# A change to a kernel

A Trainium2 kernel in Tile for eight cores. Each change is traced through the code before it is run; then its result is given, and at the end why.

## The inputs

From the reference program:

~~~python
kernel_name = 'mk_xattn_ffn_d1_seqx_r4_cf50e4'
~~~

The reference program's inputs, by name, type and shape, before any split over the cores:

~~~text
x: bfloat16 [2, 1024, 256]
ctx_1024: bfloat16 [2, 77, 256]
mask_1xSxS2_ff0: bfloat16 [1, 1024, 77]
L0_xattn_kernel_q: bfloat16 [256, 256]
L0_xattn_bias_q: bfloat16 [256]
L0_xattn_kernel_k: bfloat16 [256, 256]
L0_xattn_bias_k: bfloat16 [256]
L0_xattn_kernel_v: bfloat16 [256, 256]
L0_xattn_bias_v: bfloat16 [256]
L0_ffn_gate_w: bfloat16 [256, 32]
L0_ffn_shared_gate_w: bfloat16 [256, 512]
L0_ffn_shared_up_w: bfloat16 [256, 512]
L0_ffn_shared_down_w: bfloat16 [512, 256]
L0_ffn_routed_gate_w: bfloat16 [32, 256, 512]
L0_ffn_routed_up_w: bfloat16 [32, 256, 512]
L0_ffn_routed_down_w: bfloat16 [32, 512, 256]
~~~

## The kernel

This version passes the check below.

~~~python
import concourse.bass as bass
import concourse.tile as tile
from concourse import mybir
BF = mybir.dt.bfloat16
F16 = mybir.dt.float16
F32 = mybir.dt.float32
MD = mybir.dt.float32r
I32 = mybir.dt.int32
U32 = mybir.dt.uint32
ALU = mybir.AluOpType
ACT = mybir.ActivationFunctionType
AX = mybir.AxisListType
DRAM = bass.MemoryType.DRAM
PSUM = bass.MemoryType.PSUM
EIGHT = ("core_a", "core_b", "hbm")
FOUR = ("core_b", "hbm")
GROUP = [list(range(8))]
NOV = 2
NR = 4 + NOV
M128 = 1.5 * 2.0 ** 30
NKEY = 77
NK = 78
def input_shard_spec():
    return {
        "x": ("core_a", FOUR, None),
        "ctx_1024": ("core_a", None, None),
        "mask_1xSxS2_ff0": (None, FOUR, None),
        "L0_ffn_routed_gate_w": (EIGHT, None, None),
        "L0_ffn_routed_up_w": (EIGHT, None, None),
        "L0_ffn_routed_down_w": (EIGHT, None, None),
    }
def kernel(tc, ins, outs):
    nc = tc.nc
    V, S, G, PE, SP = nc.vector, nc.scalar, nc.gpsimd, nc.tensor, nc.sync
    out = outs[0]
    pidv = nc.vector.partition_id()
    with (
        tc.tile_pool(name="cst", bufs=1) as cst,
        tc.tile_pool(name="wk", bufs=1) as wk,
        tc.tile_pool(name="rot", bufs=2) as rot,
        tc.tile_pool(name="dram", bufs=1, space=DRAM) as dp,
        tc.tile_pool(name="ps", bufs=2, space=PSUM) as ps,
        tc.manual_schedule(),
    ):
        def load(eng, shape, src, name, pool=cst):
            t = pool.tile(shape, BF, name=name)
            eng.dma_start(out=t[:], in_=src)
            return t
        wq = load(SP, [128, 2, 256], ins["L0_xattn_kernel_q"][:].rearrange("(k p) d -> p k d", p=128), "wq")
        ctx = load(SP, [NKEY, 256], ins["ctx_1024"][0], "ctx")
        wkk = load(SP, [128, 2, 256], ins["L0_xattn_kernel_k"][:].rearrange("(k p) d -> p k d", p=128), "wkk")
        x = load(SP, [128, 2, 256], ins["x"][0].rearrange("(t p) f -> p t f", p=128), "x")
        wv = load(SP, [128, 2, 256], ins["L0_xattn_kernel_v"][:].rearrange("(k p) d -> p k d", p=128), "wv")
        bvr = load(SP, [1, 256], ins["L0_xattn_bias_v"][:].unsqueeze(0), "bvr")
        mask = load(SP, [128, 2, NKEY], ins["mask_1xSxS2_ff0"][0].rearrange("(t p) f -> p t f", p=128), "mask")
        gw = load(SP, [128, 2, 32], ins["L0_ffn_gate_w"][:].rearrange("(k p) e -> p k e", p=128), "gw")
        sg = load(SP, [128, 2, 512], ins["L0_ffn_shared_gate_w"][:].rearrange("(k p) i -> p k i", p=128), "sg")
        su = load(SP, [128, 2, 512], ins["L0_ffn_shared_up_w"][:].rearrange("(k p) i -> p k i", p=128), "su")
        sd = load(SP, [128, 4, 256], ins["L0_ffn_shared_down_w"][:].rearrange("(k p) i -> p k i", p=128), "sd")
        rg = cst.tile([128, 4, 2, 512], BF, name="rg")
        ru = cst.tile([128, 4, 2, 512], BF, name="ru")
        rd = cst.tile([128, 4, 4, 256], BF, name="rd")
        def routed_load(r, names="gud"):
            for n in names:
                dst, src, k = {"g": (rg, "L0_ffn_routed_gate_w", 2), "u": (ru, "L0_ffn_routed_up_w", 2),
                               "d": (rd, "L0_ffn_routed_down_w", 4)}[n]
                SP.dma_start(out=dst[:, r], in_=ins[src][r].rearrange("(k p) i -> p k i", p=128))
        routed_load(0)
        routed_load(1)
        tinyo = wk.tile([128, 2], F32, name="tinyo")
        tiny = wk.tile([128, 2], F32, name="tiny")
        V.memset(tiny[:], 0.0)
        S.activation(tinyo[:], tiny[:], ACT.Exp)
        onesb = cst.tile([128, 128], BF, name="onesb")
        V.memset(onesb[:], 1.0)
        V.tensor_copy(tiny[:, 0:1], onesb[:, bass.ds(pidv, 1)])
        ident = cst.tile([128, 128], BF, name="ident")
        G.affine_select(out=ident[:], in_=onesb[:], compare_op=ALU.is_equal, fill=0.0, base=0,
                        pattern=[[-1, 128]], channel_multiplier=1)
        bkc = load(G, [128, 2], ins["L0_xattn_bias_k"][:].rearrange("(k p) -> p k", p=128), "bkc")
        bq = load(G, [128, 2], ins["L0_xattn_bias_q"][:].rearrange("(k p) -> p k", p=128), "bq")
        bvc = load(G, [128, 2], ins["L0_xattn_bias_v"][:].rearrange("(k p) -> p k", p=128), "bvc")
        negc = cst.tile([128, 2], BF, name="negc")
        V.memset(negc[:], -1.0 / 256.0)
        mhalf = cst.tile([128, 2], F32, name="mhalf")
        V.memset(mhalf[:], -0.5)
        ctxT = wk.tile([128, 2, NK], BF, name="ctxT")
        V.memset(ctxT[:, :, NKEY:NK], 0.0)
        p = wk.tile([128, 2, NK], MD, name="p")
        V.memset(p[:].bitcast(F32)[:, :, NKEY:NK], 0.0)
        identf = cst.tile([128, 128], MD, name="identf")
        V.tensor_copy(identf[:], ident[:])
        ipi = cst.tile([128, 128], I32, name="ipi")
        G.iota(ipi[:], pattern=[[1, 128]], base=0, channel_multiplier=0)
        zerob = cst.tile([128, 128], BF, name="zerob")
        G.memset(zerob[:], 0.0)
        ntri = cst.tile([128, 128], BF, name="ntri")
        G.affine_select(out=ntri[:], in_=zerob[:], compare_op=ALU.is_gt, fill=-1.0, base=0,
                        pattern=[[1, 128]], channel_multiplier=-1)
        none = cst.tile([128, 128], BF, name="none")
        G.memset(none[:], -1.0)
        bkf = wk.tile([128, 2], F32, name="bkf")
        G.tensor_scalar(bkf[:], bkc[:], 1.0 / 16.0, None, op0=ALU.mult)
        tki = cst.tile([128, 16], I32, name="tki")
        G.iota(tki[:], pattern=[[128, 16]], base=0, channel_multiplier=1)
        m8 = cst.tile([128, 32, 8], F32, name="m8")
        iof = cst.tile([128, 32], F32, name="iof")
        tkf = cst.tile([128, 16], F32, name="tkf")
        iop = cst.tile([128, 128, 8], BF, name="iop")
        t1i = cst.tile([128, 8, 4], I32, name="t1i")
        t2i = cst.tile([128, 8, 4], I32, name="t2i")
        m4 = cst.tile([128, 8, 4], F32, name="m4")
        id4 = wk.tile([128, 4], F32, name="id4")
        xall = dp.tile([2048, 256], BF, name="xall")
        mall = wk.tile([128, 8, 36], F32, name="mall")
        sall = wk.tile([128, 8, 2], F32, name="sall")
        dall = dp.tile([NR * 1024, 256], BF, name="dall")
        fall = [wk.tile([128, 8, 256], BF, name=f"fall{t}") for t in range(2)]
        cc = tc.collective(replica_groups=GROUP, sems=5 + NR, shared_outs=[
            xall[:], mall[:], sall[:], dall[:], fall[0][:], fall[1][:]]).__enter__()
        sems = list(cc.sems)
        def bcast(dst, src, pattern, acquire):
            sem = sems.pop()
            inc = cc.remote_dma_broadcast_einops(dst, src, remote_sem=sem, repeat=pattern)
            cc.wait_inc(sem, inc, acquire=[acquire])
        def small(shape, dtype=F32, name="sm", tag="sm"):
            return ps.tile(shape, dtype, name=name, tag=tag)
        def fill(dst, n):
            for _ in range(n):
                PE.matmul(dst, lhsT=onesb[:, :dst.shape[0]], rhs=onesb[:, :dst.shape[-1]], start=True, stop=True)
        wps = small([128, 128], F32, "wps", tag="d")
        fill(wps[:], 17)
        wmp = small([128, 2], F32, "wmp", tag="g")
        for j in range(2):
            for k in range(2):
                PE.matmul(wmp[:, j:j + 1], lhsT=wq[:, k, j * 128:(j + 1) * 128], rhs=negc[:, 0:1],
                          start=k == 0, stop=k == 1)
        ctp = small([128, 2, 80], BF, "ctp")
        for k in range(2):
            PE.transpose(ctp[:, k, :NKEY], ctx[:, k * 128:(k + 1) * 128], ident[:NKEY, :NKEY])
        wqps = [small([128, 256], BF, "wqp", tag="ud"[j]) for j in range(2)]
        for j in range(2):
            for k in range(2):
                PE.transpose(wqps[j][:, k * 128:(k + 1) * 128], wq[:, k, j * 128:(j + 1) * 128], ident[:])
        wmn = wk.tile([128, 2], F32, name="wmn")
        wqT = wk.tile([128, 2, 256], MD, name="wqT")
        V.tensor_copy(wmn[:], wmp[:])
        S.copy(ctxT[:, :, :NKEY], ctp[:, :, :NKEY])
        S.activation(wqT[:, 0, :], wqps[0][:], ACT.Identity, bias=wmn[:, 0:1])
        V.tensor_scalar(wqT[:, 1, :], wqps[1][:], wmn[:, 1:2], None, op0=ALU.add)
        kpp = small([128, 2, NK], F32, "kpp", tag="g")
        for j in range(2):
            for k in range(2):
                PE.matmul(kpp[:, j, :], lhsT=wkk[:, k, j * 128:(j + 1) * 128], rhs=ctxT[:, k, :],
                          start=k == 0, stop=k == 1)
        xp = small([128, 2, 256], BF, "xp")
        Ap = small([128, 2, NK], F32, "Ap", tag="d")
        fill(Ap[:].rearrange("p a b -> p (a b)")[:, 0:128], 3)
        for k in range(2):
            for t in range(2):
                PE.transpose(xp[:, k, t * 128:(t + 1) * 128], x[:, t, k * 128:(k + 1) * 128], ident[:])
        st1 = wk.tile([128, 2, 6], F32, name="st1")
        mv1 = wk.tile([128, 2, 2], F32, name="mv1")
        xT = wk.tile([128, 2, 256], BF, name="xT")
        kpT = wk.tile([128, 2, NK], MD, name="kpT")
        S.activation(kpT[:, 0, :], kpp[:, 0, :], ACT.Identity, bias=bkf[:, 0:1], scale=1.0 / 16.0)
        V.tensor_scalar(kpT[:, 1, :], kpp[:, 1, :], 1.0 / 16.0, bkf[:, 1:2], op0=ALU.mult, op1=ALU.add)
        V.bn_stats(st1[:, 0, :], x[:, 0, :])
        V.bn_stats(st1[:, 1, :], x[:, 1, :])
        S.copy(xT[:], xp[:])
        for t in range(2):
            V.bn_aggr(mv1[:, t, :], st1[:, t, :])
        ve1 = wk.tile([128, 2], F32, name="ve1")
        V.tensor_scalar(ve1[:], mv1[:, :, 1], 1e-5, None, op0=ALU.add)
        bqb = wk.tile([128, 2, 128], MD, name="bqb")
        G.tensor_copy(bqb[:], bq[:].unsqueeze(2).to_broadcast([128, 2, 128]))
        bvf = wk.tile([128, 2], F32, name="bvf")
        G.tensor_copy(bvf[:], bvc[:])
        rstd1 = wk.tile([128, 2], F32, name="rstd1")
        G.tensor_tensor(rstd1[:], ve1[:], mhalf[:], op=ALU.pow)
        xc = wk.tile([128, 2, 256], F32, name="xc")
        for t in range(2):
            G.tensor_scalar(xc[:, t, :], x[:, t, :], mv1[:, t, 0:1], None, op0=ALU.subtract)
        G.tensor_scalar(iop[:], ipi[:].unsqueeze(2).to_broadcast([128, 128, 8]), -63.5, None, op0=ALU.add)
        G.memset(m8[:], 1.0)
        G.memset(m8[:, :, 0:1], 0.0)
        G.iota(t1i[:], pattern=[[128, 8], [1024, 4]], base=64, channel_multiplier=0)
        G.iota(t2i[:], pattern=[[128, 8], [0, 4]], base=3 * 1024 + 64, channel_multiplier=0)
        G.memset(m4[:], 1.0)
        G.memset(m4[:, :, 0:1], 0.0)
        for k in range(2):
            for j in range(2):
                PE.matmul(Ap[:, k, :], lhsT=wqT[:, j, k * 128:(k + 1) * 128], rhs=kpT[:, j, :],
                          start=j == 0, stop=j == 1)
        ccp = small([128, NK], F32, "ccp", tag="g")
        for j in range(2):
            PE.matmul(ccp[:], lhsT=bqb[:, j, :], rhs=kpT[:, j, :], start=j == 0, stop=j == 1)
        Ah = wk.tile([128, 2, NK], BF, name="Ah")
        Al = wk.tile([128, 2, NK], BF, name="Al")
        S.copy(Ah[:], Ap[:])
        V.tensor_tensor(Al[:], Ap[:], Ah[:], op=ALU.subtract)
        cm = wk.tile([128, 2, NKEY], F32, name="cm")
        V.tensor_tensor(cm[:], mask[:], ccp[:, :NKEY].unsqueeze(1).to_broadcast([128, 2, NKEY]), op=ALU.add)
        V.tensor_copy(iof[:], ipi[:, 0:32])
        V.tensor_copy(tkf[:], tki[:])
        V.tensor_copy(id4[:], iof[:, bass.ds(pidv * 4, 4)])
        vtp = small([128, 2, NK], F32, "vtp", tag="u")
        for j in range(2):
            for k in range(2):
                PE.matmul(vtp[:, j, :], lhsT=wv[:, k, j * 128:(j + 1) * 128], rhs=ctxT[:, k, :],
                          start=k == 0, stop=k == 1)
        vpT = wk.tile([128, 2, NK], MD, name="vpT")
        for j in range(2):
            S.activation(vpT[:, j, :], vtp[:, j, :], ACT.Identity, bias=bvf[:, j:j + 1])
        lgps = [small([128, NK], F32, "lgp") for t in range(2)]
        vpp = small([NK, 256], F32, "vpp", tag="g")
        fill(vpp[:, 0:128], 4)
        for t in range(2):
            for n, part in enumerate((Ah, Al)):
                for k in range(2):
                    PE.matmul(lgps[t][:], lhsT=xT[:, k, t * 128:(t + 1) * 128], rhs=part[:, k, :],
                              start=n == 0 and k == 0, stop=n == 1 and k == 1)
        gsp = small([128, 32], F32, "gsp", tag="d")
        for k in range(2):
            PE.matmul(gsp[:], lhsT=onesb[:], rhs=gw[:, k, :], start=k == 0, stop=k == 1)
        for k in range(2):
            PE.matmul(vpp[:], lhsT=ctxT[:, k, :], rhs=wv[:, k, :], start=k == 0, stop=False)
        PE.matmul(vpp[:], lhsT=onesb[:1, :NK], rhs=bvr[:], start=False, stop=True)
        psm = wk.tile([128, 2], F32, name="psm")
        lg = wk.tile([128, 2, NKEY], F32, name="lg")
        nmx = wk.tile([128, 2], F32, name="nmx")
        rsm = wk.tile([128, 2], F32, name="rsm")
        pT = wk.tile([NK, 2, 128], MD, name="pT")
        for t in range(2):
            V.scalar_tensor_tensor(lg[:, t, :], in0=lgps[t][:, :NKEY], scalar=rstd1[:, t:t + 1], in1=cm[:, t, :],
                                   op0=ALU.mult, op1=ALU.add)
            V.tensor_reduce(nmx[:, t:t + 1], lg[:, t, :], axis=AX.X, op=ALU.max, negate=True)
            S.activation(p[:, t, :NKEY], lg[:, t, :], ACT.Exp, bias=nmx[:, t:t + 1], scale=1.0,
                         accum_out=psm[:, t:t + 1])
        gc = wk.tile([128, 2, 32], MD, name="gc")
        gch = wk.tile([128, 2, 2, 32], BF, name="gch")
        for k in range(2):
            V.scalar_tensor_tensor(gc[:, k, :], in0=gsp[:], scalar=-1.0 / 256.0, in1=gw[:, k, :],
                                   op0=ALU.mult, op1=ALU.add)
        V.tensor_copy(gch[:, 0], gc[:].bitcast(F32))
        V.tensor_tensor(gch[:, 1], gc[:].bitcast(F32), gch[:, 0], op=ALU.subtract)
        vst = wk.tile([NK, 6], F32, name="vst")
        vmv = wk.tile([NK, 2], F32, name="vmv")
        vpx = wk.tile([NK, 258], MD, name="vpx")
        nvm = wk.tile([NK, 1], F32, name="nvm")
        ptps = [small([NK, 128], F32, "ptp", tag="du"[t]) for t in range(2)]
        fill(ptps[0][:], 8)
        PE.matmul(ptps[0][:], lhsT=p[:, 0, :], rhs=identf[:], start=True, stop=True)
        vgp = small([NK, 32], F32, "vgp", tag="g")
        for k in range(2):
            PE.matmul(vgp[:], lhsT=vpT[:, k, :], rhs=gc[:, k, :], start=k == 0, stop=k == 1)
        vgx = wk.tile([NK, 32], MD, name="vgx")
        S.copy(vgx[:], vgp[:])
        fill(ptps[1][:], 4)
        PE.matmul(ptps[1][:], lhsT=p[:, 1, :], rhs=identf[:], start=True, stop=True)
        xgp = small([128, 2, 32], F32, "xgp", tag="sm")
        for t in range(2):
            for n in range(2):
                for k in range(2):
                    PE.matmul(xgp[:, t, :], lhsT=xT[:, k, t * 128:(t + 1) * 128], rhs=gch[:, n, k, :],
                              start=n == 0 and k == 0, stop=n == 1 and k == 1)
        xg = wk.tile([128, 2, 32], F32, name="xg")
        S.copy(xg[:], xgp[:])
        rtps = [small([128, 32], F32, "rtp", tag=("u", "sm")[t]) for t in range(2)]
        rl = wk.tile([128, 2, 32], F32, name="rl")
        mx8 = wk.tile([128, 2, 8], F32, name="mx8")
        ix8 = wk.tile([128, 2, 8], U32, name="ix8")
        def router(t):
            V.scalar_tensor_tensor(rl[:, t, :], in0=rtps[t][:], scalar=rsm[:, t:t + 1], in1=xg[:, t, :],
                                   op0=ALU.mult, op1=ALU.add)
        V.reciprocal(rsm[:, 0:1], psm[:, 0:1])
        V.tensor_copy(pT[:, 0, :], ptps[0][:])
        V.bn_stats(vst[:], vpp[:])
        V.tensor_copy(pT[:, 1, :], ptps[1][:])
        V.reciprocal(rsm[:, 1:2], psm[:, 1:2])
        for t in range(2):
            fill(rtps[t][:], 8)
            PE.matmul(rtps[t][:], lhsT=pT[:, t, :], rhs=vgx[:], start=True, stop=True)
        V.bn_aggr(vmv[:], vst[:])
        router(0)
        V.tensor_scalar(nvm[:], vmv[:, 0:1], -1.0, None, op0=ALU.mult)
        S.activation(vpx[:, 0:256], vpp[:], ACT.Identity, bias=nvm[:, 0:1])
        V.max(mx8[:, 0, :], rl[:, 0, :])
        router(1)
        V.max_index(ix8[:, 0, :], mx8[:, 0, :], rl[:, 0, :])
        V.max(mx8[:, 1, :], rl[:, 1, :])
        V.tensor_copy(vpx[:, 256:258], vmv[:, 0:1].to_broadcast([NK, 2]))
        V.max_index(ix8[:, 1, :], mx8[:, 1, :], rl[:, 1, :])
        meta = wk.tile([128, 36], F32, name="meta")
        oh = wk.tile([128, 2, 32], BF, name="oh")
        V.tensor_copy(meta[:, 0:2], ix8[:, :, 0])
        V.tensor_tensor(oh[:], meta[:, 0:2].unsqueeze(2).to_broadcast([128, 2, 32]),
                        iof[:].unsqueeze(1).to_broadcast([128, 2, 32]), op=ALU.is_equal)
        ops_ = []
        fps3 = small([128, 128], F32, "fps3", tag="u")
        fill(fps3[:], 8)
        for t in range(2):
            op_ = small([128, 258], F32, "op_", tag="gd"[t])
            ops_.append(op_)
            PE.matmul(op_[:], lhsT=pT[:, t, :], rhs=vpx[:], start=True, stop=True)
        lrp = small([128, 3, 32], F32, "lrp", tag="u")
        PE.matmul(lrp[:, 0, :], lhsT=ntri[:], rhs=oh[:, 0, :], start=True, stop=False)
        PE.matmul(lrp[:, 0, :], lhsT=none[:], rhs=oh[:, 1, :], start=False, stop=True)
        PE.matmul(lrp[:, 1, :], lhsT=ntri[:], rhs=oh[:, 1, :], start=True, stop=True)
        PE.matmul(lrp[:, 2, :], lhsT=onesb[:], rhs=oh[:, 0, :], start=True, stop=False)
        PE.matmul(lrp[:, 2, :], lhsT=onesb[:], rhs=oh[:, 1, :], start=False, stop=True)
        fps = small([128, 128], F32, "fps")
        fill(fps[:], 68)
        x2 = wk.tile([128, 2, 256], F32, name="x2")
        x2b = wk.tile([128, 2, 256], BF, name="x2b")
        sq = wk.tile([128, 2, 256], BF, name="sq")
        vs2 = wk.tile([128, 2], F32, name="vs2")
        m2 = wk.tile([128, 2], F32, name="m2")
        def res2(t):
            V.scalar_tensor_tensor(x2[:, t, :], in0=ops_[t][:, 0:256], scalar=rsm[:, t:t + 1], in1=xc[:, t, :],
                                   op0=ALU.mult, op1=ALU.add)
            S.copy(x2b[:, t, :], x2[:, t, :])
        lrj = wk.tile([128, 2, 32], F32, name="lrj")
        V.scalar_tensor_tensor(lrj[:], in0=lrp[:, 0:2, :], scalar=-63.5, in1=oh[:], op0=ALU.add, op1=ALU.mult)
        V.tensor_reduce(meta[:, 2:4], lrj[:], axis=AX.X, op=ALU.add)
        S.copy(meta[:, 4:36], lrp[:, 2, :])
        bcast(mall[:], meta[:], "R p f -> S p R f", mall[:])
        for t in range(2):
            res2(t)
        bcast(xall[:].rearrange("(a p) f -> p a f", p=128), x2b[:], "R p a f -> S p (R a) f", xall[:])
        for t in range(2):
            S.activation(sq[:, t, :], x2[:, t, :], ACT.Square, accum_out=vs2[:, t:t + 1])
        ve2 = wk.tile([128, 2], F32, name="ve2")
        G.tensor_scalar(ve2[:], vs2[:], 1.0 / 256.0, 1e-5, op0=ALU.mult, op1=ALU.add)
        rstd2 = wk.tile([128, 2], F32, name="rstd2")
        G.tensor_tensor(rstd2[:], ve2[:], mhalf[:], op=ALU.pow)
        zz = wk.tile([128, 2], F32, name="zz")
        G.tensor_tensor(zz[:], mx8[:, :, 0], rstd2[:], op=ALU.mult)
        th = wk.tile([128, 2], F32, name="th")
        S.activation(th[:], zz[:], ACT.Tanh, scale=0.5)
        hb = [wk.tile([128, 256], BF, name="hb") for t in range(2)]
        S.activation(hb[0][:], x2[:, 0, :], ACT.Copy, scale=rstd2[:, 0:1])
        sc = wk.tile([128, 2], F32, name="sc")
        G.tensor_scalar(sc[:], th[:], 1.0, 0.5, op0=ALU.add, op1=ALU.mult)
        G.tensor_tensor(sc[:], sc[:], rstd2[:], op=ALU.mult)
        bcast(sall[:], sc[:], "R p f -> S p R f", sall[:])
        G.memset(rg[0:1, 2, 0, 0:1], 0.0)
        routed_load(2, "gu")
        S.activation(tinyo[:], hb[0][:, 0:2], ACT.Silu)
        cn4 = wk.tile([128, 4, 8], F32, name="cn4")
        oh4 = wk.tile([128, 8, 2, 4], F32, name="oh4")
        inc4 = wk.tile([128, 4, 8], F32, name="inc4")
        oh4f = oh4[:].rearrange("p c t e -> p (c t) e")
        w0 = wk.tile([128, 16, 4], F32, name="w0")
        r5 = wk.tile([128, 8, 2, 5], F32, name="r5")
        rk = wk.tile([128, 16], F32, name="rk")
        b128 = wk.tile([128, 16], F32, name="b128")
        pos = wk.tile([128, 16], BF, name="pos")
        PARTS = ((0, 6), (6, 12), (12, 16))
        A1 = [wk.tile([128, 128, b - a], BF, name=f"A1{a}") for a, b in PARTS]
        R0 = wk.tile([128, 16, 4], F16, name="R0")
        n4 = wk.tile([128, 4], F32, name="n4")
        v4 = wk.tile([128, 4], F32, name="v4")
        x4 = wk.tile([128, 4], F32, name="x4")
        c4 = wk.tile([128, 16, 4], F32, name="c4")
        co = wk.tile([128, 16], F32, name="co")
        M = wk.tile([128, 16, NR], F32, name="M")
        b4 = b128[:].unsqueeze(2).to_broadcast([128, 16, 4])
        V.tensor_copy(cn4[:], mall[:, :, bass.ds(pidv * 4 + 4, 4)].rearrange("p c e -> p e c"))
        G.tensor_copy(r5[:, :, :, 4], mall[:, :, 2:4])
        V.tensor_tensor(oh4[:], mall[:, :, 0:2].unsqueeze(3).to_broadcast([128, 8, 2, 4]),
                        id4[:].unsqueeze(1).unsqueeze(1).to_broadcast([128, 8, 2, 4]), op=ALU.is_equal)
        V.tensor_tensor_scan(inc4[:].rearrange("p e c -> p (e c)"), m8[:, 0:4, :].rearrange("p e c -> p (e c)"),
                             cn4[:].rearrange("p e c -> p (e c)"), 0.0, op0=ALU.mult, op1=ALU.add)
        V.tensor_tensor(w0[:], oh4f, tkf[:].unsqueeze(2).to_broadcast([128, 16, 4]), op=ALU.mult)
        V.tensor_tensor(r5[:, :, :, 0:4], inc4[:].rearrange("p e c -> p c e").unsqueeze(2).to_broadcast([128, 8, 2, 4]),
                        oh4[:], op=ALU.mult)
        V.tensor_scalar(n4[:], inc4[:, :, 7], -64.5, M128, op0=ALU.add, op1=ALU.add)
        V.tensor_reduce(rk[:], r5[:].rearrange("p c t e -> p (c t) e"), axis=AX.X, op=ALU.add)
        V.tensor_scalar(n4[:], n4[:], M128, 0.0, op0=ALU.subtract, op1=ALU.max)
        V.tensor_scalar(b128[:], rk[:], M128, M128, op0=ALU.add, op1=ALU.subtract)
        V.tensor_tensor_scan(v4[:], onesb[:, 0:4], n4[:], 0.0, op0=ALU.mult, op1=ALU.add)
        V.tensor_tensor(pos[:], rk[:], b128[:], op=ALU.subtract)
        V.scalar_tensor_tensor(R0[:], in0=b4, scalar=0.0, in1=w0[:], op0=ALU.is_equal, op1=ALU.mult)
        for (a, b), A in zip(PARTS, A1):
            V.tensor_tensor(A[:], iop[:, :, 0:b - a], pos[:, a:b].unsqueeze(1).to_broadcast([128, 128, b - a]),
                            op=ALU.is_equal)
        V.tensor_tensor(x4[:], v4[:], n4[:], op=ALU.subtract)
        V.tensor_tensor(c4[:], oh4f, x4[:].unsqueeze(1).to_broadcast([128, 16, 4]), op=ALU.mult)
        V.tensor_reduce(co[:], c4[:], axis=AX.X, op=ALU.add)
        def bycol(dst, R):
            for (a, b), A in zip(PARTS, A1):
                for c in range(a, b):
                    PE.matmul(dst[:], lhsT=A[:, :, c - a], rhs=R[:, c, :], start=c == 0, stop=c == 15)
        fps2 = small([128, 128], F32, "fps")
        ixp = small([128, 4], F32, "ixp")
        bycol(ixp, R0)
        idx = wk.tile([128, NR], U32, name="idx")
        V.tensor_copy(idx[:, 0:4], ixp[:])
        V.tensor_tensor(co[:], co[:], b128[:], op=ALU.add)
        V.scalar_tensor_tensor(M[:, :, 0:4], in0=b4, scalar=0.0, in1=oh4f, op0=ALU.is_equal, op1=ALU.mult)
        V.scalar_tensor_tensor(co[:], in0=b128[:], scalar=0.0, in1=co[:], op0=ALU.is_gt, op1=ALU.mult)
        for j in range(NOV):
            V.tensor_scalar(M[:, :, 4 + j], co[:], 128.0 * (j + 1), None, op0=ALU.is_equal)
        gts = []
        def gather(r):
            Gt = rot.tile([128, 256], BF, name="Gt", bufs=NR)
            G.indirect_dma_start(out=Gt[:], out_offset=None, in_=xall[:],
                                 in_offset=bass.IndirectOffsetOnAxis(ap=idx[:, r:r + 1], axis=0))
            gts.append(Gt)
        gather(0)
        G.memset(rd[0:1, 2, 0, 0:1], 0.0)
        routed_load(2, "d")
        routed_load(3)
        for r in range(1, 4):
            gather(r)
        def ffn_gu(xT_, wg, wu):
            gp = ps.tile([128, 4, 128], F32, name="gp", tag="g")
            up = ps.tile([128, 4, 128], F32, name="up", tag="u")
            for m in range(4):
                for k in range(2):
                    PE.matmul(gp[:, m, :], lhsT=wg(k, m), rhs=xT_[:, k, :], start=k == 0, stop=k == 1)
            for m in range(4):
                for k in range(2):
                    PE.matmul(up[:, m, :], lhsT=wu(k, m), rhs=xT_[:, k, :], start=k == 0, stop=k == 1)
            return gp, up
        def ffn_h(gp, up):
            gs = rot.tile([128, 4, 128], BF, name="gs")
            S.activation(gs[:], gp[:], ACT.Silu)
            hT = rot.tile([128, 4, 128], BF, name="hT")
            V.tensor_tensor(hT[:], gs[:], up[:], op=ALU.mult)
            return hT
        def ffn_d(hT, wd):
            dps = small([128, 256], F32, "dps", tag="d")
            for m in range(4):
                PE.matmul(dps[:], lhsT=hT[:, m, :], rhs=wd(m), start=m == 0, stop=m == 3)
            return dps
        h2T = wk.tile([128, 2, 2, 128], BF, name="h2T")
        def h2_(t):
            h2p = small([128, 2, 128], BF, "h2p")
            for k in range(2):
                PE.transpose(h2p[:, k, :], hb[t][:, k * 128:(k + 1) * 128], ident[:])
            S.copy(h2T[:, t], h2p[:])
        h2_(0)
        c32 = wk.tile([128, 32, 8], F32, name="c32")
        S.copy(c32[:], mall[:, :, 4:36].rearrange("p c e -> p e c"))
        R2 = wk.tile([128, 16, NOV + NR], F16, name="R2")
        V.tensor_tensor(R2[:, :, 0:NOV], M[:, :, 4:NR], tkf[:].unsqueeze(2).to_broadcast([128, 16, NOV]), op=ALU.mult)
        V.tensor_tensor(R2[:, :, NOV:].rearrange("p (c t) r -> p c t r", t=2),
                        M[:].rearrange("p (c t) r -> p c t r", t=2),
                        sall[:].unsqueeze(3).to_broadcast([128, 8, 2, NR]), op=ALU.mult)
        fill(fps2[:], 16)
        sw = (lambda k, m: sg[:, k, m * 128:(m + 1) * 128], lambda k, m: su[:, k, m * 128:(m + 1) * 128])
        sgu = ffn_gu(h2T[:, 0, :, :], *sw)
        ixo = small([128, NOV + NR], F32, "ixo")
        bycol(ixo, R2)
        V.tensor_copy(idx[:, 4:NR], ixo[:, 0:NOV])
        scs = wk.tile([128, NR], F32, name="scs")
        V.tensor_copy(scs[:], ixo[:, NOV:])
        for r in range(4, NR):
            gather(r)
        dgs = [rot.tile([128, 128], F16, name="dg", bufs=NR) for r in range(NR)]
        def mkdg(r):
            V.tensor_scalar(dgs[r][:], ident[:], scs[:, r:r + 1], None, op0=ALU.mult)
        basef = wk.tile([128, 2, 256], F32, name="basef")
        def base(t, dps):
            V.scalar_tensor_tensor(m2[:, t:t + 1], in0=ops_[t][:, 256:257], scalar=rsm[:, t:t + 1],
                                   in1=mv1[:, t, 0:1], op0=ALU.mult, op1=ALU.add)
            V.scalar_tensor_tensor(basef[:, t, :], in0=dps[:], scalar=m2[:, t:t + 1], in1=x2[:, t, :],
                                   op0=ALU.add, op1=ALU.add)
        mkdg(0)
        mkdg(1)
        shT = ffn_h(*sgu)
        eo = wk.tile([128, NOV, 4], F32, name="eo")
        for j in range(NOV):
            V.tensor_scalar(eo[:, j, :], v4[:], 128.0 * j, None, op0=ALU.is_le)
        eos = wk.tile([128, NOV], F32, name="eos")
        V.tensor_reduce(eos[:], eo[:], axis=AX.X, op=ALU.add)
        eoi = wk.tile([128, NOV], I32, name="eoi")
        for r in range(2, NR):
            mkdg(r)
        V.tensor_scalar(eoi[:], eos[:], 3.0, None, op0=ALU.min)
        e32 = wk.tile([128, 32, 8], F32, name="e32")
        n32 = wk.tile([128, 32], F32, name="n32")
        v32 = wk.tile([128, 32], F32, name="v32")
        tab = wk.tile([128, 3, 32], F32, name="tab")
        ow = wk.tile([128, 2, 3, 32], F32, name="ow")
        owr = wk.tile([128, 2, 3], F32, name="owr")
        ork = wk.tile([128, 2], F32, name="ork")
        ob = wk.tile([128, 2], F32, name="ob")
        od = wk.tile([128, 2], F32, name="od")
        orow = wk.tile([128, 2], U32, name="orow")
        own_ops = [
            lambda: V.tensor_tensor_scan(e32[:].rearrange("p e c -> p (e c)"), m8[:].rearrange("p e c -> p (e c)"),
                                         c32[:].rearrange("p e c -> p (e c)"), 0.0, op0=ALU.mult, op1=ALU.add),
            lambda: V.tensor_copy(tab[:, 1, :], t1i[:].rearrange("p a b -> p (a b)")),
            lambda: V.tensor_scalar(n32[:], e32[:, :, 7], -64.5, M128, op0=ALU.add, op1=ALU.add),
            lambda: V.tensor_copy(tab[:, 0, :], e32[:, :, bass.ds(pidv, 1)].rearrange("p e o -> p (e o)")),
            lambda: V.tensor_scalar(n32[:], n32[:], M128, 0.0, op0=ALU.subtract, op1=ALU.max),
            lambda: V.tensor_tensor_scan(v32[:], m4[:].rearrange("p a b -> p (a b)"), n32[:], 0.0,
                                         op0=ALU.mult, op1=ALU.add),
            lambda: V.tensor_tensor(v32[:], v32[:], n32[:], op=ALU.subtract),
            lambda: V.scalar_tensor_tensor(tab[:, 2, :], in0=v32[:], scalar=8.0,
                                           in1=t2i[:].rearrange("p a b -> p (a b)"), op0=ALU.mult, op1=ALU.add),
            lambda: V.tensor_tensor(ow[:], oh[:].unsqueeze(2).to_broadcast([128, 2, 3, 32]),
                                    tab[:].unsqueeze(1).to_broadcast([128, 2, 3, 32]), op=ALU.mult),
            lambda: V.tensor_reduce(owr[:], ow[:], axis=AX.X, op=ALU.add),
            lambda: V.tensor_tensor(ork[:], owr[:, :, 0], meta[:, 2:4], op=ALU.add),
            lambda: V.tensor_scalar(ob[:], ork[:], M128, M128, op0=ALU.add, op1=ALU.subtract),
            lambda: V.scalar_tensor_tensor(od[:], in0=ob[:], scalar=8.0, in1=owr[:, :, 2], op0=ALU.mult, op1=ALU.add),
            lambda: V.tensor_tensor(od[:], od[:], owr[:, :, 1], op=ALU.subtract),
            lambda: V.scalar_tensor_tensor(od[:], in0=ob[:], scalar=0.0, in1=od[:], op0=ALU.is_gt, op1=ALU.mult),
            lambda: V.tensor_tensor(od[:], od[:], owr[:, :, 1], op=ALU.add),
            lambda: V.tensor_tensor(od[:], od[:], ob[:], op=ALU.subtract),
            lambda: V.scalar_tensor_tensor(od[:], in0=ork[:], scalar=-0.5, in1=od[:], op0=ALU.add, op1=ALU.add),
            lambda: V.tensor_copy(orow[:], od[:]),
        ]
        def own(n):
            for _ in range(min(n, len(own_ops))):
                own_ops.pop(0)()
        gTs, gus, hTs = {}, {}, {}
        def weights(r):
            if r < 4:
                return (lambda k, m: rg[:, r, k, m * 128:(m + 1) * 128],
                        lambda k, m: ru[:, r, k, m * 128:(m + 1) * 128], lambda m: rd[:, r, m, :])
            ev = nc.tensor.value_load(eoi[0:1, r - 4:r - 3], min_val=0, max_val=3)
            return (lambda k, m: rg[:, bass.ds(ev, 1), k, m * 128:(m + 1) * 128].rearrange("p o f -> p (o f)"),
                    lambda k, m: ru[:, bass.ds(ev, 1), k, m * 128:(m + 1) * 128].rearrange("p o f -> p (o f)"),
                    lambda m: rd[:, bass.ds(ev, 1), m, :].rearrange("p o f -> p (o f)"))
        def tp_(r):
            tp = small([128, 2, 128], F32, "tp")
            for k in range(2):
                PE.matmul(tp[:, k, :], lhsT=gts[r][:, k * 128:(k + 1) * 128], rhs=dgs[r][:], start=True, stop=True)
            gT = rot.tile([128, 2, 128], BF, name="gT", bufs=3)
            V.tensor_copy(gT[:], tp[:])
            gTs[r] = gT
        ws = {}
        def gu_(r):
            ws[r] = weights(r)
            gus[r] = ffn_gu(gTs[r], *ws[r][:2])
        def h_(r):
            hTs[r] = ffn_h(*gus[r])
        def d_out(r, dps):
            dsb = rot.tile([128, 256], BF, name="dsb", bufs=3)
            S.copy(dsb[:], dps[:])
            drow = dall[r * 1024:(r + 1) * 1024, :]
            bcast(drow.rearrange("(c p) f -> p c f", p=128), dsb[:].unsqueeze(1), "R p o f -> S p (R o) f", drow)
        def d_(r):
            d_out(r, ffn_d(hTs[r], ws[r][2]))
        def gu_d_(r):
            wg, wu, _ = ws[r + 1] = weights(r + 1)
            gp = ps.tile([128, 4, 128], F32, name="gp", tag="g")
            up = ps.tile([128, 4, 128], F32, name="up", tag="u")
            dps = small([128, 256], F32, "dps", tag="d")
            for m in range(4):
                for k in range(2):
                    PE.matmul(gp[:, m, :], lhsT=wg(k, m), rhs=gTs[r + 1][:, k, :], start=k == 0, stop=k == 1)
            for m in range(4):
                PE.matmul(dps[:], lhsT=hTs[r][:, m, :], rhs=ws[r][2](m), start=m == 0, stop=m == 3)
                for k in range(2):
                    PE.matmul(up[:, m, :], lhsT=wu(k, m), rhs=gTs[r + 1][:, k, :], start=k == 0, stop=k == 1)
            gus[r + 1] = gp, up
            gs = rot.tile([128, 4, 128], BF, name="gs")
            S.activation(gs[:], gp[:], ACT.Silu)
            d_out(r, dps)
            hTs[r + 1] = rot.tile([128, 4, 128], BF, name="hT")
            V.tensor_tensor(hTs[r + 1][:], gs[:], up[:], op=ALU.mult)
        fill(fps2[:], 8)
        tp_(0)
        gu_(0)
        tp_(1)
        h_(0)
        base(0, ffn_d(shT, lambda m: sd[:, m, :]))
        for r in range(NR):
            if r + 2 < NR:
                tp_(r + 2)
            if 4 <= r + 1 < NR:
                gu_d_(r)
            else:
                if r + 1 < NR:
                    gu_(r + 1)
                    h_(r + 1)
                d_(r)
            own(4)
        S.activation(hb[1][:], x2[:, 1, :], ACT.Copy, scale=rstd2[:, 1:2])
        h2_(1)
        base(1, ffn_d(ffn_h(*ffn_gu(h2T[:, 1, :, :], *sw)), lambda m: sd[:, m, :]))
        own(99)
        Fs = []
        for t in range(2):
            F = rot.tile([128, 256], BF, name="F")
            Fs.append(F)
            G.indirect_dma_start(out=F[:], out_offset=None, in_=dall[:],
                                 in_offset=bass.IndirectOffsetOnAxis(ap=orow[:, t:t + 1], axis=0))
        for t in range(2):
            fin = rot.tile([128, 256], BF, name="fin")
            V.tensor_tensor(fin[:], Fs[t][:], basef[:, t, :], op=ALU.add)
            bcast(fall[t][:], fin[:], "R p f -> S p R f", fall[t][:])
            SP.dma_start(out=out[:].flatten_outer_dims().rearrange("(c t p) f -> t p c f", t=2, p=128)[t],
                         in_=fall[t][:])
~~~

## The check

Each version is built for the chip and then run in the instruction-level simulator with its race detector on. The run must end, and the outputs must be finite and agree with the reference within bounds. A version can fail by a data race, a semaphore race, a deadlock, NaN or inf, wrong values, a read of memory that it has not written, or a refusal by the build. The simulator fills memory that was never written with NaN and refuses most reads of bytes that still belong to an earlier tile. Tile gives a tile its slot at its first write; tiles of one tag take their slots in the order in which the code first writes them, while other ready work may be reordered; a deadlock over slots is found when the kernel is built.

## Change 1, to the kernel above

~~~diff
--- before.py
+++ after.py
@@ -129,7 +129,7 @@
             for _ in range(n):
                 PE.matmul(dst, lhsT=onesb[:, :dst.shape[0]], rhs=onesb[:, :dst.shape[-1]], start=True, stop=True)
         wps = small([128, 128], F32, "wps", tag="d")
-        fill(wps[:], 17)
+        fill(wps[:], 18)
         wmp = small([128, 2], F32, "wmp", tag="g")
         for j in range(2):
             for k in range(2):
@@ -148,10 +148,11 @@
         S.copy(ctxT[:, :, :NKEY], ctp[:, :, :NKEY])
         S.activation(wqT[:, 0, :], wqps[0][:], ACT.Identity, bias=wmn[:, 0:1])
         V.tensor_scalar(wqT[:, 1, :], wqps[1][:], wmn[:, 1:2], None, op0=ALU.add)
-        kpp = small([128, 2, NK], F32, "kpp", tag="g")
+        kpps = [small([128, NK], F32, "kpp", tag="gu"[j]) for j in range(2)]
+        fill(kpps[0][:], 1)
         for j in range(2):
             for k in range(2):
-                PE.matmul(kpp[:, j, :], lhsT=wkk[:, k, j * 128:(j + 1) * 128], rhs=ctxT[:, k, :],
+                PE.matmul(kpps[j][:], lhsT=wkk[:, k, j * 128:(j + 1) * 128], rhs=ctxT[:, k, :],
                           start=k == 0, stop=k == 1)
         xp = small([128, 2, 256], BF, "xp")
         Ap = small([128, 2, NK], F32, "Ap", tag="d")
@@ -159,12 +160,13 @@
         for k in range(2):
             for t in range(2):
                 PE.transpose(xp[:, k, t * 128:(t + 1) * 128], x[:, t, k * 128:(k + 1) * 128], ident[:])
+        fill(Ap[:].rearrange("p a b -> p (a b)")[:, 0:128], 1)
         st1 = wk.tile([128, 2, 6], F32, name="st1")
         mv1 = wk.tile([128, 2, 2], F32, name="mv1")
         xT = wk.tile([128, 2, 256], BF, name="xT")
-        kpT = wk.tile([128, 2, NK], MD, name="kpT")
-        S.activation(kpT[:, 0, :], kpp[:, 0, :], ACT.Identity, bias=bkf[:, 0:1], scale=1.0 / 16.0)
-        V.tensor_scalar(kpT[:, 1, :], kpp[:, 1, :], 1.0 / 16.0, bkf[:, 1:2], op0=ALU.mult, op1=ALU.add)
+        kpT = [wk.tile([128, NK], MD, name=f"kpT{j}") for j in range(2)]
+        S.activation(kpT[0][:], kpps[0][:], ACT.Identity, bias=bkf[:, 0:1], scale=1.0 / 16.0)
+        V.tensor_scalar(kpT[1][:], kpps[1][:], 1.0 / 16.0, bkf[:, 1:2], op0=ALU.mult, op1=ALU.add)
         V.bn_stats(st1[:, 0, :], x[:, 0, :])
         V.bn_stats(st1[:, 1, :], x[:, 1, :])
         S.copy(xT[:], xp[:])
@@ -190,11 +192,11 @@
         G.memset(m4[:, :, 0:1], 0.0)
         for k in range(2):
             for j in range(2):
-                PE.matmul(Ap[:, k, :], lhsT=wqT[:, j, k * 128:(k + 1) * 128], rhs=kpT[:, j, :],
+                PE.matmul(Ap[:, k, :], lhsT=wqT[:, j, k * 128:(k + 1) * 128], rhs=kpT[j][:],
                           start=j == 0, stop=j == 1)
         ccp = small([128, NK], F32, "ccp", tag="g")
         for j in range(2):
-            PE.matmul(ccp[:], lhsT=bqb[:, j, :], rhs=kpT[:, j, :], start=j == 0, stop=j == 1)
+            PE.matmul(ccp[:], lhsT=bqb[:, j, :], rhs=kpT[j][:], start=j == 0, stop=j == 1)
         Ah = wk.tile([128, 2, NK], BF, name="Ah")
         Al = wk.tile([128, 2, NK], BF, name="Al")
         S.copy(Ah[:], Ap[:])
@@ -214,7 +216,7 @@
             S.activation(vpT[:, j, :], vtp[:, j, :], ACT.Identity, bias=bvf[:, j:j + 1])
         lgps = [small([128, NK], F32, "lgp") for t in range(2)]
         vpp = small([NK, 256], F32, "vpp", tag="g")
-        fill(vpp[:, 0:128], 4)
+        fill(vpp[:, 0:128], 6)
         for t in range(2):
             for n, part in enumerate((Ah, Al)):
                 for k in range(2):
@@ -249,14 +251,14 @@
         vpx = wk.tile([NK, 258], MD, name="vpx")
         nvm = wk.tile([NK, 1], F32, name="nvm")
         ptps = [small([NK, 128], F32, "ptp", tag="du"[t]) for t in range(2)]
-        fill(ptps[0][:], 8)
+        fill(ptps[0][:], 12)
         PE.matmul(ptps[0][:], lhsT=p[:, 0, :], rhs=identf[:], start=True, stop=True)
         vgp = small([NK, 32], F32, "vgp", tag="g")
         for k in range(2):
             PE.matmul(vgp[:], lhsT=vpT[:, k, :], rhs=gc[:, k, :], start=k == 0, stop=k == 1)
         vgx = wk.tile([NK, 32], MD, name="vgx")
         S.copy(vgx[:], vgp[:])
-        fill(ptps[1][:], 4)
+        fill(ptps[1][:], 6)
         PE.matmul(ptps[1][:], lhsT=p[:, 1, :], rhs=identf[:], start=True, stop=True)
         xgp = small([128, 2, 32], F32, "xgp", tag="sm")
         for t in range(2):
@@ -310,7 +312,7 @@
         PE.matmul(lrp[:, 2, :], lhsT=onesb[:], rhs=oh[:, 0, :], start=True, stop=False)
         PE.matmul(lrp[:, 2, :], lhsT=onesb[:], rhs=oh[:, 1, :], start=False, stop=True)
         fps = small([128, 128], F32, "fps")
-        fill(fps[:], 68)
+        fill(fps[:], 56)
         x2 = wk.tile([128, 2, 256], F32, name="x2")
         x2b = wk.tile([128, 2, 256], BF, name="x2b")
         sq = wk.tile([128, 2, 256], BF, name="sq")
@@ -328,8 +330,10 @@
         for t in range(2):
             res2(t)
         bcast(xall[:].rearrange("(a p) f -> p a f", p=128), x2b[:], "R p a f -> S p (R a) f", xall[:])
-        for t in range(2):
-            S.activation(sq[:, t, :], x2[:, t, :], ACT.Square, accum_out=vs2[:, t:t + 1])
+        r5 = wk.tile([128, 8, 2, 5], F32, name="r5")
+        S.activation(sq[:, 0, :], x2[:, 0, :], ACT.Square, accum_out=vs2[:, 0:1])
+        S.copy(r5[:, :, :, 4], mall[:, :, 2:4])
+        S.activation(sq[:, 1, :], x2[:, 1, :], ACT.Square, accum_out=vs2[:, 1:2])
         ve2 = wk.tile([128, 2], F32, name="ve2")
         G.tensor_scalar(ve2[:], vs2[:], 1.0 / 256.0, 1e-5, op0=ALU.mult, op1=ALU.add)
         rstd2 = wk.tile([128, 2], F32, name="rstd2")
@@ -338,7 +342,7 @@
         G.tensor_tensor(zz[:], mx8[:, :, 0], rstd2[:], op=ALU.mult)
         th = wk.tile([128, 2], F32, name="th")
         S.activation(th[:], zz[:], ACT.Tanh, scale=0.5)
-        hb = [wk.tile([128, 256], BF, name="hb") for t in range(2)]
+        hb = [wk.tile([128, 256], BF, name=f"hb{t}") for t in range(2)]
         S.activation(hb[0][:], x2[:, 0, :], ACT.Copy, scale=rstd2[:, 0:1])
         sc = wk.tile([128, 2], F32, name="sc")
         G.tensor_scalar(sc[:], th[:], 1.0, 0.5, op0=ALU.add, op1=ALU.mult)
@@ -352,7 +356,6 @@
         inc4 = wk.tile([128, 4, 8], F32, name="inc4")
         oh4f = oh4[:].rearrange("p c t e -> p (c t) e")
         w0 = wk.tile([128, 16, 4], F32, name="w0")
-        r5 = wk.tile([128, 8, 2, 5], F32, name="r5")
         rk = wk.tile([128, 16], F32, name="rk")
         b128 = wk.tile([128, 16], F32, name="b128")
         pos = wk.tile([128, 16], BF, name="pos")
@@ -367,7 +370,6 @@
         M = wk.tile([128, 16, NR], F32, name="M")
         b4 = b128[:].unsqueeze(2).to_broadcast([128, 16, 4])
         V.tensor_copy(cn4[:], mall[:, :, bass.ds(pidv * 4 + 4, 4)].rearrange("p c e -> p e c"))
-        G.tensor_copy(r5[:, :, :, 4], mall[:, :, 2:4])
         V.tensor_tensor(oh4[:], mall[:, :, 0:2].unsqueeze(3).to_broadcast([128, 8, 2, 4]),
                         id4[:].unsqueeze(1).unsqueeze(1).to_broadcast([128, 8, 2, 4]), op=ALU.is_equal)
         V.tensor_tensor_scan(inc4[:].rearrange("p e c -> p (e c)"), m8[:, 0:4, :].rearrange("p e c -> p (e c)"),
~~~

### Trace

1. The hunks in order.
 - `fill(wps[:], 18)`: one more warm-up matmul into `wps`, tag d.
 - `kpps`: one [128, 2, 78] tile in tag g becomes two [128, 78] tiles in tags g and u, with one fill into `kpps[0]`.
 - One more fill into `Ap[..., 0:128]`, after the `xp` transposes.
 - `kpT` becomes a list of two [128, 78] float32r tiles. The `Ap` and `ccp` matmuls index it as `kpT[j][:]`.
 - Fill counts change: `vpp` 4 to 6, `ptps[0]` 8 to 12, `ptps[1]` 4 to 6, `fps` 68 to 56.
 - The `r5` tile is created earlier. Its column 4 is written by ScalarE between the two Square activations, and the GpSimd copy is removed.
 - `hb` gets the names `hb0` and `hb1`.

2. Legality of the `kpps[0]` fill. `dst.shape[0]` is 128 and `dst.shape[-1]` is 78, so the operands are `onesb[:, :128]` and `onesb[:, :78]`, giving a [128, 78] output of 312 bytes in one bank. `onesb` is set by `V.memset(onesb[:], 1.0)`. The fill is a closed group with `start=True, stop=True`. The following matmul with k=0 has `start=True`, which overwrites the 78 columns, and k=1 accumulates. Nothing from the fill survives into `kpT[0]`.

3. Does tag u still have a slot for `kpps[1]` and for everything after it? PSUM has four tags, d, g, u and sm, each with `bufs=2`, which is eight banks, and the tag set is unchanged. First writes on u in the new order are `wqps[0]`, `kpps[1]`, `vtp`, `ptps[1]`, `rtps[0]`, `fps3`, `lrp`, then `up`.
 - `wqps[0]` takes one slot and `kpps[1]` the other.
 - `vtp` needs `wqps[0]` released; its last reader is `S.activation(wqT[:, 0, :], wqps[0][:], ...)`, far ahead on ScalarE and dependent only on the transposes and `wmn`.
 - `ptps[1]` needs `kpps[1]` released; its reader is `V.tensor_scalar(kpT[1][:], kpps[1][:], ...)`, which needs only PE output and `bkf`.
 - `rtps[0]` needs `vtp` released by the `vpT` activations, and from there the predecessors are those of the old code.
 No wait runs from an early instruction to a later one, so no slot cycle forms.

4. Tag g: `wmp`, `kpps[0]`, `ccp`, `vpp`, `vgp`, the same count as before, with `kpps[0]` in place of `kpp`. `ccp` needs `wmp`, read by `V.tensor_copy(wmn[:], wmp[:])`. `vpp` needs `kpps[0]`, read by the ScalarE activation into `kpT[0]`. Both readers stand before the code that needs the slot.

5. Bank collisions around `kpps`. ScalarE reads `kpps[0]` and VectorE reads `kpps[1]`, at possibly the same time. The Trainium skill's PSUM page says two engines in one bank and quadrant at once raise an error. Here the tiles have different tags and therefore different banks, so this pair may overlap. PE writes `kpps[1]` while ScalarE reads `kpps[0]`; that is also two banks.

6. The extra `Ap` fill. `Ap` takes its slot at the first fill of 3, which is unchanged. The added one comes after the transposes into `xp`, which is another tag and bank. The real products follow in order on PE: k=0 j=0 has `start=True`, j=1 adds, then k=1 j=0 clears the bank's bits, leaving the finished data of `Ap[:, 0, :]`, and j=1 adds where its own bits are set. Columns 0 to 155 are all rewritten before `S.copy(Ah[:], Ap[:])`.

7. `kpT` as two tiles. Are the names distinct slots in a `bufs=1` pool? Yes, `kpT0` and `kpT1`; each is written whole, 78 columns, before the `Ap` and `ccp` matmuls. Column 77 comes from `V.memset(ctxT[:, :, NKEY:NK], 0.0)` through the matmul, so it is finite. `kpT[0][:]` for j=0 and `kpT[1][:]` for j=1 match the old slices, and no other line uses `kpT`. The matmul dtype stays float32r on both operands.

8. The other fill counts. `vpp[:, 0:128]` with 78 rows is overwritten by the k=0 matmul with `start=True`. `ptps[0]` and `ptps[1]` are each overwritten by a `start=True` matmul of all 128 columns. `fps` and `wps` are never read. Counts 18, 6, 12, 6 and 56 affect time only.

9. The moved `r5` write: who fills `mall` before ScalarE reads it? `bcast(mall[:], meta[:], ...)` ends in `cc.wait_inc(sem, inc, acquire=[acquire])` with `mall[:]`, and it stands above `S.copy(r5[:, :, :, 4], mall[:, :, 2:4])`. The acquired tile orders later readers, ScalarE included. Shapes are [128, 8, 2] on both sides, fp32 in SBUF, legal for ScalarE.

10. Can that blocking read deadlock the eight cores? ScalarE is FIFO, so everything it does later waits until all cores' `meta` has arrived. A core's `meta` needs `meta[:, 0:2]` and `meta[:, 2:4]` from VectorE and `S.copy(meta[:, 4:36], lrp[:, 2, :])`, which is ahead of the new copy on ScalarE. The two `S.copy(x2b...)` in `res2` also precede it, so the `xall` sends do not depend on it. `sc` and the `sall` send come after it, but no `mall` send depends on `sall`. Every core can send `mall` before any core blocks, so no cycle. The engine that carries `wait_inc` is not printed; no printed instruction before the `mall` send depends on the new copy.

11. Is `r5` complete at its reader? `V.tensor_tensor(r5[:, :, :, 0:4], ...)` writes columns 0 to 3 and ScalarE column 4, disjoint bytes. The `V.tensor_reduce(rk[:], r5...)` reads all five, so Tile makes it wait for the ScalarE copy. The Python name `r5` is bound once, above all its uses, and the old binding is removed.

12. The copy sits between two Squares with accumulator outputs. The first Square writes `vs2[:, 0:1]` as its own result, and the second `vs2[:, 1:2]`. The two `accum_out` columns are separate, and the copy asks for no accumulator output, so no sum is carried through it.

13. What did the removed GpSimd copy order? It read `mall` on GpSimd. Later GpSimd work uses `idx`, `xall`, `rg` and `rd`; each has its own tracked dependence, so nothing leaned on that wait.

14. `hb`. The tiles used one name in a `bufs=1` pool; now two slots, 512 more bytes per partition, a small growth. `hb[0]` is read by `tinyo` Silu and `h2_(0)`, `hb[1]` by `h2_(1)` after its own write near the end. Separate slots only remove a wait.

15. Weighing. No fault was met. The riskiest new access is ScalarE's read of `mall` for `r5`, closed by the `wait_inc(..., acquire=[acquire])` of the `mall` broadcast above it and by the send's ScalarE work standing earlier in the queue. Next is `kpps[1]` in tag u, closed by the early `kpT[1]` read. The forecast is that the version passes.

Verdict before the run: it passes the check (chance of passing: 92 in 100).

### Result

The version passed the check.

## Why change 1 passed

A near version deadlocked:

~~~text
concourse.bass_interp.DeadlockException: Deadlock detected!
Tile kpT_259 (needed by I-261, InstTensorScalarPtr from kernel.py::169) is waiting for a slot of tag 'kpT' (without tag= or offset=, a tile's tag is its name) of pool 'wk' (bufs=1); all of that tag's slots are held by kpT_258.
If the tiles on a line above must be live at the same time, raise bufs= for their tag or give some of them another tag.
Core 0, ins I-262, InstBNStats from kernel.py::170 deadlocked waiting for instruction I-261, InstTensorScalarPtr from kernel.py::169 to start in instruction I-262
[cut]
~~~

From that version to this one:

~~~diff
--- before.py
+++ after.py
@@ -165,5 +165,5 @@
         mv1 = wk.tile([128, 2, 2], F32, name="mv1")
         xT = wk.tile([128, 2, 256], BF, name="xT")
-        kpT = [wk.tile([128, NK], MD, name="kpT") for j in range(2)]
+        kpT = [wk.tile([128, NK], MD, name=f"kpT{j}") for j in range(2)]
         S.activation(kpT[0][:], kpps[0][:], ACT.Identity, bias=bkf[:, 0:1], scale=1.0 / 16.0)
         V.tensor_scalar(kpT[1][:], kpps[1][:], 1.0 / 16.0, bkf[:, 1:2], op0=ALU.mult, op1=ALU.add)
@@ -343,5 +343,5 @@
         th = wk.tile([128, 2], F32, name="th")
         S.activation(th[:], zz[:], ACT.Tanh, scale=0.5)
-        hb = [wk.tile([128, 256], BF, name="hb") for t in range(2)]
+        hb = [wk.tile([128, 256], BF, name=f"hb{t}") for t in range(2)]
         S.activation(hb[0][:], x2[:, 0, :], ACT.Copy, scale=rstd2[:, 0:1])
         sc = wk.tile([128, 2], F32, name="sc")
~~~

The likeliest place to break is the split of `kpT`. Pool `wk` has `bufs=1`, and the printed message states the rule: without `tag=` or `offset=`, a tile's tag is its name, so here two tiles of one name share one slot. `name=f"kpT{j}"` gives each tile its own tag and slot.

The near version wrote `name="kpT"` twice. `kpT[0]` took the slot at the ScalarE activation, and the `V.tensor_scalar` into `kpT[1]` (I-261) waited for it. The slot frees only after the last reader of `kpT[0]`. The `Ap` loop reads `kpT[0]`, `kpT[1]`, `kpT[0]`, `kpT[1]`, and the `ccp` loop then reads `kpT[0]` again. The first matmul that needs `kpT[1]` stands on PE ahead of later `kpT[0]` readers, so release waits for a tile that waits for release. I-262, `V.bn_stats`, then waits behind I-261, as the message says.

The printed part of the message names only the `kpT` tag. `hb` also had one name in the passing kernel. It was safe there because the last read of `hb[0]`, in `h2_(0)`, stands well before the write of `hb[1]`, and nothing before that needs `hb[1]`.

On a chip. No chip run of this version is shown, and a pass in the simulator leaves that open.

The trace in hindsight. The forecast was right. Step 7 decided it: two names make two slots in a `bufs=1` pool. It did not work out the cycle that one name causes.

Step 13 is false in "Later GpSimd work uses `idx`, `xall`, `rg` and `rd`". The `G.memset(rg[0:1, 2, 0, 0:1], 0.0)` stands before the removed copy; the printed `G.` calls after it are the gathers by `idx` from `xall`, the `rd` memset, and the last gathers by `orow` from `dall`.

Step 10 left the engine of `wait_inc` open as unprinted. By default it executes nothing and holds no engine; this core's later reads and writes of `mall` wait, with what stands behind them on their engines. The pass settles that the new ScalarE order ends in the simulator.

To carry over. When one tile in a `bufs=1` pool is split into several that are read in turn, check that each has its own name or tag, and trace whether a later reader of the first stands behind a reader of the second.
